# A change to a kernel

A Trainium2 kernel in raw Bass. Each change is traced through the code before it is run; then its result is given, and at the end why.

## The inputs

The reference program's inputs, by name, type and shape:

~~~text
x: float32 [32, 32, 256]
ctx_1024: float32 [32, 257, 256]
mask_1x1xSxS2_fk1: float32 [1, 1, 32, 257]
L0_xattn_Wq: float32 [256, 256]
L0_xattn_bq: float32 [256]
L0_xattn_Wk: float32 [256, 256]
L0_xattn_bk: float32 [256]
L0_xattn_Wv: float32 [256, 256]
L0_xattn_bv: float32 [256]
L0_xattn_Wo: float32 [256, 256]
L0_xattn_bo: float32 [256]
L0_attn_Wqkv: float32 [256, 768]
L0_attn_conv_w: float32 [256, 16, 4]
L0_attn_conv_b: float32 [256]
L0_attn_null_k: float32 [1, 1, 256]
L0_attn_null_v: float32 [1, 1, 256]
L0_attn_W_out: float32 [256, 256]
L0_attn_b_out: float32 [256]
L0_ffn_router_w: float32 [8, 256]
L0_ffn_w1: float32 [8, 1024, 256]
L0_ffn_b1: float32 [8, 1024]
L0_ffn_w2: float32 [8, 256, 1024]
L0_ffn_b2: float32 [8, 256]
L1_xattn_Wq: float32 [256, 256]
L1_xattn_Wk: float32 [256, 256]
L1_xattn_Wv: float32 [256, 256]
L1_xattn_Wo: float32 [256, 256]
L1_xattn_q_norm_w: float32 [16]
L1_xattn_k_norm_w: float32 [16]
L1_ffn_w_gate: float32 [256, 8]
L1_ffn_w1: float32 [8, 256, 512]
L1_ffn_w3: float32 [8, 256, 512]
L1_ffn_w2: float32 [8, 512, 256]
~~~

## The kernel

This version passes the check below. Parts that the changes do not touch are left out, as marked.

~~~python
from contextlib import ExitStack
import concourse.bass as bass
import numpy as np
from concourse import mybir
F32 = mybir.dt.float32
U32 = mybir.dt.uint32
I32 = mybir.dt.int32
ALU = mybir.AluOpType
ACT = mybir.ActivationFunctionType
AX_X = mybir.AxisListType.X
P = 128
B, T, D = 32, 32, 256
S = 257
NH, HD = 16, 16
KC = D // P
NT = B * T // P
QB = P // T
# ... lines 18 to 36 left out
C_IDENT, C_SAME, C_PAIR, C_HM1, C_HM16 = 0, 128, 160, 162, 170
C_CS, C_BD, C_KEEP, C_TOKB, C_EVEN, C_RQ, C_RK = 178, 1202, 1458, 1586, 1714, 1716, 1748
# ... lines 39 to 45 left out
NCONST = C_FIRST + 1
HG = 3
# ... lines 48 to 102 left out
def perceiver_block(nc, io, out):
    ctx = ExitStack()
    with ctx:
# ... lines 106 to 111 left out
        bank = [lower[:, i, :] for i in range(4)] + [upper[:, i, :] for i in range(4)]
        const = sb("const", [P, NCONST])
        vec = sb("vec", [P, NVEC])
        ident = const[:, C_IDENT:C_IDENT + P]
# ... lines 116 to 127 left out
        wo = [sb(f"wo{l}", [P, KC, D]) for l in range(2)]
# ... lines 129 to 136 left out
        vlast = [sb(f"vlast{l}", [P, KC, B]) for l in range(2)]
        klast = sb("klast", [P, KC, B])
        vwo = sb("vwo", [QB, NT, D])
        wo_pair = wqkv[:, :, 0:2 * D].rearrange("p c (e d) -> p c e d", e=2)
        arena = sb("arena", [P, 26000])
        class Arena:
            def __init__(self):
                self.at = 0
            def take(self, *shape):
                n = int(np.prod(shape))
                v = arena[:, self.at:self.at + n]
                self.at += n
                assert self.at <= 26000, self.at
                if len(shape) == 1:
                    return v
                names = "abcd"[:len(shape)]
                return v.rearrange(f"p ({' '.join(names)}) -> p {' '.join(names)}",
                                   **{m: s for m, s in zip(names, shape)})
# ... lines 155 to 186 left out
        ar = Arena()
        ctxb = [ar.take(KC, QS) for _ in range(2)]
        dctx = [ar.take(KC, QB, LASTKEY) for _ in range(2)]
        ktb = [ar.take(KC, S) for _ in range(2)]
        vb = [ar.take(KW2, D) for _ in range(2)]
        kraw = [[ar.take(KW2, D) for _ in range(QB)] for _ in range(2)]
        ksq = [ar.take(KW2, D) for _ in range(2)]
        kn = [ar.take(KW2, D) for _ in range(2)]
        krope = [ar.take(KW2, D) for _ in range(2)]
# ... lines 196 to 202 stand in the diff
        assert ar.at < 21024
        probT = [ar.take(KW2, 4, P) for _ in range(2)]
        parts_of = ar.take(P)
        assert ar.at < 21536
# ... lines 207 to 218 stand in the diff
        rowmax = [xsmall[:, 24 + 4 * i:28 + 4 * i] for i in range(2)]
        root_v = sb("root_v", [P, NT * NH])
        root_t = sb("root_t", [P, NT * NH])
        root_y = sb("root_y", [P, NT * NH], I32)
        qss = root_t
        qr = sb("qr", [P, NT * NH])
        rope_q = ropew[:, 0:32]
        KEYS_AHEAD = (2, 8)
# ... lines 227 to 232 stand in the diff
            pair = (n + c - k2) // 2 if isinstance(n, int) else it + (k + c - k2) // 2
            return n + c, k2, (j + by) % QB, pair
        def there(n):
            return not isinstance(n, int) or 0 <= n < NT
        def batch(n, j):
            return QB * n + j
# ... lines 239 to 243 left out
        ar = Arena()
# ... lines 245 to 259 left out
        ar = Arena()
# ... lines 261 to 265 left out
        keep = const[:, C_KEEP:C_KEEP + P]
        ar = Arena()
        HC = (H0 // P, H1 // P)
        EW = (KC * H0 + H0 // P * D, 2 * KC * H1 + H1 // P * D)
# ... lines 270 to 307 left out
        def _(sp):
            sp.dma_start(x[:, :, :], io["x"].rearrange("(t p) d -> p t d", p=P)).then_inc(x_loaded, 16)
            sp.dma_start(const[:, :], io["const"]).then_inc(const_loaded, 16)
            sp.dma_start(vec[:, :], io["vec"]).then_inc(const_loaded, 16)
            def cross_weights(l):
                for dst, src in ((wq[l], "q"), (wkv[l], "kv"), (wo[l], "o")):
                    sp.dma_start(dst[:, :, :], io[f"w{l}{src}"].rearrange("(c p) n -> p c n", p=P)).then_inc(wx_loaded[l], 16)
            cross_weights(0)
            def load_ctx(l, k, n):
                sp.dma_start(ctxb[k], io["ctxT"].rearrange("(c p) n -> p c n", p=P)[:, :, bass.ds(n * QS, QS)])\
                  .then_inc(xs[l][f"ctx{k}"], 16)
            def cross_loads(l):
                load_ctx(l, 0, 0)
                load_ctx(l, 1, 1)
                if l == 0:
# ... lines 323 to 326 left out
                    for h in range(QB):
                        sp.dma_start(negmask[T * h:T * h + T, :], io["mask"]).then_inc(mask_loaded, 16)
# ... lines 329 to 334 left out
                with sp.Fori(1, NT // 2) as it:
                    for k in range(2):
                        sp.wait_ge(xs[l]["kw"], (2 * it + k - 1) * QB * KW2)
                        sp.wait_ge(xs[l]["dc"], (2 * it + k - 1) * QB)
                        load_ctx(l, k, 2 * it + k)
            def expert_traffic(l):
                q = ms
                base = l * NTILE
                def weights(m, k):
                    e = sp.value_load(tile_expert[0:1, bass.ds(m, 1)], min_val=0, max_val=E_ - 1)
                    sp.dma_start(ew[k][:, 0:EW[l]], io[f"ew{l}"][:, bass.ds(e * EW[l], EW[l])]).then_inc(q[f"w{k}"], 16)
                    if l == 0:
                        sp.dma_start(eb1[k], io["b1"][:, bass.ds(e * (H0 // P), H0 // P)]).then_inc(q[f"w{k}"], 16)
                def tokens(m, k):
                    sp.dma_start(exs[k], xslot[l][bass.ds(m * P, P), :]).then_inc(q[f"xs{k}"], 16)
                def store(m, k):
                    sp.wait_ge(q["dnc"], base + m + 1)
                    sp.dma_start(yslot[l][bass.ds(m * P, P), :], eys[k % 2]).then_inc(q[f"ys{k % 2}"], 16)
# ... lines 353 to 377 left out
            for l in range(2):
                sp.dma_start(xslot[l].rearrange("(t p) d -> p t d", p=P),
                             zero[:, :].unsqueeze(1).to_broadcast([P, NTILE, D])).then_inc(zeroed, 16)
# ... lines 381 to 387 left out
        def after(eng, sem, value):
            if not isinstance(value, int) or value > 0:
                eng.wait_ge(sem, value)
# ... lines 391 to 422 left out
        def _(pe):
            mm = nc.tensor.matmul
# ... lines 425 to 434 left out
            def cross(l, early=False):
# ... lines 436 to 443 left out
                def last_outputs():
                    for b in range(4):
                        for t in range(2):
                            n = 2 * b + t
                            for c in range(KC):
                                ins = mm(bank[b][0:QB, t * D:t * D + D], vlast[l][:, c, QB * n:QB * n + QB], wo[l][:, c, :],
                                         start=(c == 0), stop=(c == KC - 1))
                        ins.then_inc(q["vww"], 1)
                def last_keys():
                    for c in range(KC):
                        ins = mm(bank[7][0:B, 0:D], ctxl[:, c, :], wkv[l][:, c, 0:D], start=(c == 0), stop=(c == KC - 1))
                    ins.then_inc(q["lastkeys"], 1)
                def turn_last_keys():
                    pe.wait_ge(q["lastkeys"], 5)
                    for c in range(KC):
                        ins = nc.tensor.transpose(bank[5][:, c * B:c * B + B], lraw[0:B, c * P:c * P + P], ident[0:B, 0:B])
                    ins.then_inc(q["lastkeys"], 1)
                def emptied_before(n, k, j, w, kind):
# ... lines 462 to 464 left out
                    if kind == "values" and there(n3):
                        pe.wait_ge(q["kc"], KW2 * batch(n3, j3) + w + 1)
                    elif kind != "turned" and l == 1 and there(n2):
                        pe.wait_ge(q["tc"], KW2 * batch(n2, j2) + w + 1)
                    elif not isinstance(b, int) or b >= 0:
# ... lines 470 to 472 left out
                def keys(n, k, j, it, w):
                    n2, k2, j2, pair = ahead(n, k, j, it, KEYS_AHEAD[l])
                    if not there(n2):
                        return
                    emptied_before(n, k, j, w, "keys")
                    if w == 0:
                        pe.wait_ge(q[f"ctx{k2}"], 16 * (pair + 1))
                    for c in range(KC):
                        if l == 0:
                            o, a, v = bank[6 + w][:, 0:S], wkv[l][:, c, w * P:w * P + P], ctxb[k2][:, c, j2 * S:j2 * S + S]
                        else:
                            o, a, v = bank[6 + w][:, 0:D], ctxb[k2][:, c, j2 * S + w * P:j2 * S + w * P + P], wkv[l][:, c, 0:D]
                        ins = mm(o, a, v, start=(c == 0), stop=(c == KC - 1))
                    ins.then_inc(q["kw"], 1)
                def turn_keys(n, k, j, it, w):
                    n2, k2, j2, pair = ahead(n, k, j, it, TURN_AHEAD)
                    if not there(n2):
# ... lines 490 to 492 left out
                    for c in range(KC):
                        ins = nc.tensor.transpose(bank[6 + w][:, c * P:c * P + P], krope[j2 % 2][:, w, c * P:c * P + P], ident)
                    ins.then_inc(q["tw"], 1)
                def values(n, k, j, it, w):
                    n2, k2, j2, pair = ahead(n, k, j, it, 1)
                    if not there(n2):
                        return
                    emptied_before(n, k, j, w, "values")
                    pe.wait_ge(q["dc"], batch(n2, j2) + 1)
                    for c in range(KC):
                        ins = mm(bank[6 + w][:, 0:D], dctx[k2][:, c, j2, w * P:w * P + P], wkv[l][:, c, D:2 * D],
                                 start=(c == 0), stop=(c == KC - 1))
                    ins.then_inc(q["vw"], 1)
                def scores(n, k, j, it):
                    n2, k2, j2, pair = ahead(n, k, j, it, 1)
                    if not there(n2):
                        return
                    b2 = batch(n2, j2)
                    if l == 0:
                        pe.wait_ge(q["kc"], KW2 * b2 + KW2)
                        after(pe, q["masked"], 4 * b2)
                    else:
                        pe.wait_ge(q["tc"], KW2 * b2 + KW2)
                        pe.wait_ge(q["kl"], b2 + 1)
                        after(pe, q["probs"], 4 * b2)
                    if j2 == 0:
                        pe.wait_ge(q["qbd"], KC * n2 + KC)
                    for i in range(4):
                        rows = slice(32 * i, 32 * i + 32)
                        for c in range(KC):
                            ins = mm(bank[i][64 * c:64 * c + 64, 0:S],
                                     xq[k2][rows, c, j2, :, :].rearrange("p e q -> p (e q)"), ktb[j2 % 2][rows, c, :],
                                     start=True, stop=True)
                    ins.then_inc(q["scores"], 1)
                def turns(n, k, j, it, w):
                    if not there(n):
# ... lines 529 to 532 left out
                    after(pe, q["turnc"], KW2 * b + w)
                    for i in range(4):
                        ins = nc.tensor.transpose(bank[4][:, i * P:i * P + P], prob[j % 2][:, i, w * P:w * P + P], ident)
                    ins.then_inc(q["turnw"], 1)
                def weigh(n, k, j, it):
                    if not there(n):
# ... lines 539 to 547 stand in the diff
                        for w in range(KW2):
                            for i in range(4):
                                mm(bank[5][32 * i:32 * i + 32, 64 * c:64 * c + 64],
# ... lines 551 to 574 stand in the diff
                    turn_keys(n, k, j, it, 1)
                    turns(n, k, j, it, 0)
                    keys(n, k, j, it, 0)
                    turns(n, k, j, it, 1)
                    if there(n):
                        project(n, k, j)
                    keys(n, k, j, it, 1)
                    values(n, k, j, it, 0)
                    values(n, k, j, it, 1)
                    weigh(n, k, j, it)
                def slot(n, k, j, it):
# ... lines 586 to 601 stand in the diff
                        m, h = divmod(i, 2)
                        pe.wait_ge(ln_copied, 4 * 0 + 2 * h + 2)
                        after(pe, q["qc"], i - 1)
                        for c in range(KC):
                            ins = mm(bank[4 + i % 2][:, :], wq[0][:, c, m * P:m * P + P], xnT[:, c, h * 512:h * 512 + 512],
                                     start=(c == 0), stop=(c == KC - 1))
# ... lines 608 to 620 left out
                else:
                    for t in range(NT):
                        pe.wait_ge(ln_copied, 4 * 3 + t // 2 + 1)
                        after(pe, q["qc"], t - 1)
                        for c in range(KC):
                            ins = mm(bank[4 + t % 2][:, 0:D], xnT[:, c, t * P:t * P + P], wq[1][:, c, :],
# ... lines 627 to 635 left out
                    for b in range(4):
                        for t in range(2):
                            for c in range(KC):
                                ins = nc.tensor.transpose(bank[b][:, (2 * t + c) * P:(2 * t + c + 1) * P],
                                                          xn[:, 2 * b + t, c * P:c * P + P], ident)
# ... lines 641 to 645 left out
            def fold_output():
# ... lines 647 to 649 left out
                for o in range(KC):
                    for i in range(KC):
                        ins = nc.tensor.transpose(bank[4][:, o * D + i * P:o * D + i * P + P], wout[:, i, o * P:o * P + P], ident)
                ins.then_inc(q["wow"], 1)
                for o in range(KC):
                    ins = mm(bank[7][:, 0:D], vec[:, V_BO + o:V_BO + o + 1].to_broadcast([P, P]),
                             const[:, C_CS + o * 2 * D:C_CS + o * 2 * D + D], start=(o == 0), stop=(o == KC - 1))
                ins.then_inc(q["bow"], 1)
                pe.wait_ge(q["wfc"], 1)
                for i in range(KC):
                    for o in range(KC):
                        ins = mm(bank[5 + i][:, :], woT[:, o, i * P:i * P + P],
                                 const[:, C_CS + o * 2 * D:C_CS + (o + 1) * 2 * D], start=(o == 0), stop=(o == KC - 1))
                    ins.then_inc(q["wfw"], 1)
            def self_short():
                q = selfs[0]
                def project(i):
                    m, h = ITEMS[i]
                    after(pe, q["prc"], i - 1)
                    for c in range(KC):
                        ins = mm(bank[4 + i % 2][:, :], wqkv[:, c, m * P:m * P + P], xnT[:, c, h * 512:h * 512 + 512],
                                 start=(c == 0), stop=(c == KC - 1))
                    ins.then_inc(q["prw"], 1)
                def compress(kind, c):
                    for f in range(CF):
                        ins = mm(bank[(6, 0)[kind] + c][:, 0:B * (NKEY - 1)], bdw[:, c * CF + f, :],
                                 (kT, vT)[kind][:, c, f:TOK:CF], start=(f == 0), stop=(f == CF - 1))
                    ins.then_inc(q["cvw"], 1)
                def values(n):
                    after(pe, q["vbd"], n)
                    after(pe, q["normed"], n - 1)
                    for c in range(KC):
                        ins = nc.tensor.transpose(bank[0][0:KG, c * P:c * P + P], vcT[:, c, n, :, :].rearrange("p r k -> p (r k)"),
                                                  ident)
                    ins.then_inc(q["vrw"], 1)
                def scores(n):
                    pe.wait_ge(q["kbd"], KC * (n + 1))
                    after(pe, q["masked"], n)
                    for c in range(KC):
                        ins = mm(bank[4 + c][:, 0:8 * KQ], qT[:, c, n * P:n * P + P],
                                 kbd[n % 2][:, c, :, :].rearrange("p h k -> p (h k)"), start=True, stop=True)
                    ins.then_inc(q["sw"], 1)
# ... lines 692 to 699 left out
                def weigh(n):
                    pe.wait_ge(q["ptc"], n + 1)
                    pe.wait_ge(q["vbd"], min(n + 2, NT))
                    for a in range(2 * HG):
                        at, end = HG * HD * a, min(HG * HD * (a + 1), D)
                        ins = mm(bank[0][:, D + at:D + end], scT[n % 2][0:KG, a, :], vbd[n % 2][0:KG, at:end],
                                 start=True, stop=True)
                    ins.then_inc(q["pvw"], 1)
# ... lines 708 to 761 left out
            def self_gram():
# ... lines 763 to 784 left out
                def weigh(n):
# ... lines 786 to 792 left out
                    ins.then_inc(q["pvw"], 1)
                def turn_back(n):
                    pe.wait_ge(q["outc"], n + 1)
# ... lines 796 to 809 left out
            def experts(l, s):
# ... lines 811 to 842 left out
                def hidden(m, k, it):
                    pe.wait_ge(q["xsc"], base + m + 1)
                    pe.wait_ge(q[f"w{k}"], (32 if l == 0 else 16) * (2 * l * OF[k] + it + 1))
                    for half in range(2):
# ... lines 847 to 850 left out
                        for i in range(4):
                            for c in range(KC):
                                at = c * H0 + (4 * half + i) * P if l == 0 else half * KC * H1 + c * H1 + i * P
# ... lines 854 to 856 left out
                def lower(m, k):
                    pe.wait_ge(q["upc"], 2 * base + (2 if l == 0 else 1) * (m + 1))
                    after(pe, q["dnc"], base + m - 1)
                    for i in range(nh):
                        at = EW[l] - nh * D + i * D
# ... lines 862 to 889 left out
        def _(act):
# ... lines 891 to 900 left out
            def cross(l, early=False):
                q = xs[l]
                def last_values():
                    act.wait_ge(q["lvw"], 1)
                    for m in range(KC):
                        raw = bank[6][:, m * B:m * B + B]
                        if l == 0:
                            ins = A(vlast[l][:, m, :], raw, ACT.Identity, bias=vec[:, V_BV + m:V_BV + m + 1])
                        else:
                            ins = A(vlast[l][:, m, :], raw, copy)
                    ins.then_inc(q["lvc"], 1)
                def keys(n, k, j, it, w):
                    n2, k2, j2, pair = ahead(n, k, j, it, KEYS_AHEAD[l])
                    if not there(n2):
                        return
                    b2 = batch(n2, j2)
                    act.wait_ge(q["kw"], KW2 * b2 + w + 1)
                    if l == 1:
                        after(act, q["kn"], b2 - 2 * QB + 1)
                        A(kraw[k2][j2][:, w, :], bank[6 + w][:, 0:D], copy).then_inc(q["kc"], 1)
                        return
                    after(act, q["scores"], b2 - 1)
                    A(ktb[j2 % 2][:, w, :], bank[6 + w][:, 0:S], ACT.Identity, bias=vec[:, V_BK + w:V_BK + w + 1])\
                        .then_inc(q["kc"], 1)
                def squares(n, k, j, it):
                    n2, k2, j2, pair = ahead(n, k, j, it, SUMS_AHEAD)
                    if l == 0 or not there(n2):
# ... lines 928 to 932 left out
                def turned_keys(n, k, j, it, w):
                    n2, k2, j2, pair = ahead(n, k, j, it, TURN_AHEAD)
                    if l == 0 or not there(n2):
# ... lines 936 to 938 left out
                    after(act, q["scores"], b2 - 1)
                    A(ktb[j2 % 2][:, :, w * P:w * P + P], bank[6 + w][:, 0:D].rearrange("p (c r) -> p c r", c=KC), copy)\
                        .then_inc(q["tc"], 1)
                def values(n, k, j, it, w):
                    n2, k2, j2, pair = ahead(n, k, j, it, 1)
                    if not there(n2):
                        return
                    b2 = batch(n2, j2)
                    act.wait_ge(q["vw"], KW2 * b2 + w + 1)
                    after(act, q["pvw"], b2 - 1)
                    A(vb[j2 % 2][:, w, :], bank[6 + w][:, 0:D], copy).then_inc(q["vc"], 1)
                def exps(n, k, j, it, half):
                    n2, k2, j2, pair = ahead(n, k, j, it, 1)
                    if not there(n2):
                        return
                    b2 = batch(n2, j2)
# ... lines 955 to 961 stand in the diff
                          accum_out=rowsum[j2 % 2][:, i:i + 1]).then_inc(q["probs"], 1)
                def turned(n, k, j, it):
                    if not there(n):
                        return
                    b = batch(n, j)
                    act.wait_ge(q["turnw"], KW2 * b + 1)
                    after(act, q["pvw"], b - 1)
                    A(probT[j % 2][:, 0, :, :].rearrange("p i q -> p (i q)"), bank[4][:, :], copy).then_inc(q["turnc"], 1)
                def shared(n, k, j, it):
                    if not there(n):
                        return
                    b = batch(n, j)
                    act.wait_ge(q["pvw"], b + 1)
                    A(parts_of, bank[5][:, P:2 * P], copy).then_inc(q["partc"], 1)
                def second_slot(n, k, j, it):
# ... lines 977 to 980 left out
                    keys(n, k, j, it, 0)
                    keys(n, k, j, it, 1)
                    exps(n, k, j, it, 0)
                    exps(n, k, j, it, 1)
                    values(n, k, j, it, 0)
                    values(n, k, j, it, 1)
                    shared(n, k, j, it)
                def slot(n, k, j, it):
                    if l == 1:
                        second_slot(n, k, j, it)
# ... lines 991 to 1002 stand in the diff
                        act.wait_ge(q["qw"], i + 1)
                        A(qT[:, m, h * 512:h * 512 + 512], bank[4 + i % 2][:, :], ACT.Identity,
                          bias=vec[:, V_BQ + m:V_BQ + m + 1]).then_inc(q["qc"], 1)
                    last_values()
                    slots(act, slot, -KEYS_AHEAD[l])
# ... lines 1008 to 1012 left out
                else:
# ... lines 1014 to 1018 left out
                    for b in range(4):
                        act.wait_ge(q["vww"], b + 1)
                        A(vwo[:, 2 * b:2 * b + 2, :], bank[b][0:QB, :].rearrange("j (n d) -> j n d", d=D), copy)\
# ... lines 1022 to 1037 left out
            def self_short():
# ... lines 1039 to 1043 left out
                def compressed(kind, c):
# ... lines 1045 to 1049 left out
                    else:
                        for r in range(HG):
                            ins = A(vcT[:, c, :, r, :].rearrange("p n (b k) -> p n b k", k=NKEY)[:, :, :, 1:NKEY],
                                    raw.rearrange("p (n b k) -> p n b k", b=QB, k=NKEY - 1), ACT.Identity, bias=bias)
# ... lines 1054 to 1058 left out
                def turned(n):
                    act.wait_ge(q["ptw"], n + 1)
                    after(act, q["pvw"], n - 1)
# ... lines 1062 to 1089 left out
            def self_gram():
# ... lines 1091 to 1104 left out
                def weighed(n):
                    act.wait_ge(q["pvw"], n + 1)
                    after(act, q["backw"], n - 1)
                    A(gout[n % 2].rearrange("p r q -> p (r q)"), bank[2][:, :], copy).then_inc(q["outc"], 1)
# ... lines 1109 to 1117 left out
            def experts(l):
# ... lines 1119 to 1126 left out
                def body(m, k, it, more=True):
                    if l == 0:
                        act.wait_ge(q[f"w{k}"], 32 * (it + 1))
                        for half in range(2):
                            act.wait_ge(q["upw"], 2 * m + half + 1)
                            for i in range(4):
                                c = 4 * half + i
                                ins = A(eh[k % 2][:, c, :], bank[1 + half][:, i * P:i * P + P], ACT.Gelu_apprx_tanh,
# ... lines 1135 to 1152 left out
        def _(dve):
# ... lines 1154 to 1159 left out
            def ln(s):
# ... lines 1161 to 1170 left out
                V.tensor_scalar(ln_ve[:, :], ln_mv[:, :, 1], 1e-5, None, ALU.add).then_inc(ln_var, 1)
                dve.wait_ge(ln_std, s + 1)
                mine(V.reciprocal(ln_rs[:, :], ln_sd[:, :]))
                for t in range(NT):
# ... lines 1175 to 1177 left out
                    V.tensor_scalar(to, of, ln_mv[:, t, 0:1], ln_rs[:, t:t + 1], ALU.subtract, ALU.mult).then_inc(ln_norm, 1)
            def finish(ins, q, t):
                ins.then_inc(x_ready if t == NT - 1 else q, 1)
            def cross(l, early=False):
                q = xs[l]
                def maxima(n, k, j, it, half):
                    n2, k2, j2, pair = ahead(n, k, j, it, 1)
                    if not there(n2):
# ... lines 1186 to 1188 left out
                    dve.wait_ge(q["scores"], b2 + 1)
# ... lines 1190 to 1192 left out
                    two = slice(2 * half, 2 * half + 2)
                    if l == 0:
                        V.memset(spare[:, :], 0.0)
                        for i in (2 * half, 2 * half + 1):
                            V.tensor_tensor_reduce(prob[p][:, i, :], bank[i][:, 0:S], negmask[:, :], 1.0,
                                                   float(np.finfo(np.float32).min), ALU.add, ALU.max,
                                                   rowmax[p][:, i:i + 1]).then_inc(q["masked"], 1)
                        dve.wait_ge(q["masked"], 4 * b2 + 2 * half + 2)
                        V.tensor_scalar(negmax[p][:, two], rowmax[p][:, two], -1.0, None, ALU.mult).then_inc(q["negmax"], 1)
                    else:
                        V.tensor_reduce(negmax[p][:, two], lower[:, two, 0:S], AX_X, ALU.max, negate=True)\
                         .then_inc(q["negmax"], 1)
                def shares(n, k, j, it):
                    if not there(n):
# ... lines 1207 to 1221 stand in the diff
                    b = batch(n, j)
                    dve.wait_ge(q["turnw"], KW2 * b + 2)
                    after(dve, q["pvw"], b - 1)
                    V.tensor_copy(probT[j % 2][:, 1, :, :].rearrange("p i q -> p (i q)"), bank[4][:, :]).then_inc(q["turnc"], 1)
# ... lines 1226 to 1245 stand in the diff
                    ins = V.tensor_tensor(xv, xv, bank[5][:, 0:D], ALU.add)
                    if isinstance(n, int) and n == NT - 1:
                        ins.then_inc(x_ready, 1)
                        return
                    ins.then_inc(q["xa"], 1)
                    dve.wait_ge(q["xa"], n + 1)
                    V.bn_stats(ln_stats.rearrange("p t s -> p (t s)")[:, bass.ds(n * 6, 6)],
                               x.rearrange("p t d -> p (t d)")[:, bass.ds(n * D, D)])
                def sums(n, k, j, it):
                    n2, k2, j2, pair = ahead(n, k, j, it, SUMS_AHEAD)
                    if not there(n2):
# ... lines 1257 to 1261 left out
                    V.tensor_reduce(kss[:, KW2 * j2:KW2 * j2 + KW2, :].rearrange("p w h -> p (w h)"),
                                    ksq[j2 % 2].rearrange("p w (h d) -> p (w h) d", d=HD), AX_X, ALU.add).then_inc(q["ss"], 1)
                    if j2 < QB - 1:
                        return
                    dve.wait_ge(q["ss"], b2 + 1)
                    after(dve, q["kn"], QB * n2)
# ... lines 1268 to 1272 left out
                    inv_root(flat(kr), flat(kss), QB * KW2 * NH, rooted)
                def norm(n, k, j, it):
                    n2, k2, j2, pair = ahead(n, k, j, it, NORM_AHEAD)
                    if not there(n2):
# ... lines 1277 to 1280 left out
                    V.tensor_tensor(kn[j2 % 2].rearrange("p w (h d) -> p (w h) d", d=HD),
                                    kraw[k2][j2].rearrange("p w (h d) -> p (w h) d", d=HD),
                                    kr[:, KW2 * j2:KW2 * j2 + KW2, :].rearrange("p w h -> p (w h)").unsqueeze(2)
                                    .to_broadcast([P, KW2 * NH, HD]), ALU.mult).then_inc(q["kn"], 1)
                def inv_root(dst, src, w, step, r=P):
# ... lines 1286 to 1288 left out
                    step(V.tensor_scalar(v, src, 1e-6 * HD, None, ALU.add))
                    step(V.tensor_scalar(yi, v.bitcast(I32), 1, None, ALU.logical_shift_right))
                    step(V.tensor_scalar(yi, yi, -1.0, float(0x5f3759df - 2 ** 31), ALU.mult, ALU.add))
                    for i in range(3):
                        step(V.scalar_tensor_tensor(t, v, 0.5, y, ALU.mult, ALU.mult))
                        step(V.tensor_tensor(t, t, y, ALU.mult))
                        step(V.scalar_tensor_tensor(dst if i == 2 else y, t, 1.5, y, ALU.subtract, ALU.mult))
                def second_slot(n, k, j, it):
                    n0, k0, j0, _ = ahead(n, k, j, it, -1)
                    norm(n, k, j, it)
                    if there(n0):
                        merge(n0, k0, j0)
# ... lines 1301 to 1307 stand in the diff
                def slot(n, k, j, it):
                    if l == 1:
# ... lines 1310 to 1322 stand in the diff
                    mine(V.tensor_scalar(negmask[:, :], negmask[:, :], -1e9, None, ALU.mult))
                    for t in range(NT):
                        ins = V.tensor_tensor(x[:, t, :], x[:, t, :], bo_bc[:, :], ALU.add)
                    mine(ins)
                    slots(dve, slot, -KEYS_AHEAD[l])
                elif early:
# ... lines 1329 to 1331 left out
                    mine(V.tensor_reduce(lss[0:B, :], lsq[0:B, :].rearrange("p (h d) -> p h d", d=HD), AX_X, ALU.add))
                    inv_root(lr[0:B, :], lss[0:B, :], NH, mine, B)
                    V.tensor_tensor(lsq[0:B, :].rearrange("p (h d) -> p h d", d=HD), lraw[0:B, :].rearrange("p (h d) -> p h d", d=HD),
                                    lr[0:B, :].unsqueeze(2).to_broadcast([B, NH, HD]), ALU.mult).then_inc(q["lastkeys"], 1)
                    slots(dve, slot, -KEYS_AHEAD[l], 1 - EARLY)
                    return
                else:
# ... lines 1339 to 1342 left out
                    bc = lambda v, n: v.unsqueeze(1).to_broadcast([P, NT * NH, n])
                    dve.wait_ge(q["qc"], NT)
                    mine(V.tensor_reduce(qss[:, :], h3(q1), AX_X, ALU.add))
                    inv_root(qr[:, :], qss[:, :], NT * NH, mine)
                    mine(V.tensor_tensor(h3(q0), h3(q0), qr[:, :].unsqueeze(2).to_broadcast([P, NT * NH, HD]), ALU.mult))
                    dve.wait_ge(q["rw"], 1)
                    V.tensor_tensor(h3(q1), h3(q0), bc(rope_q[:, 0:HD], HD), ALU.mult)
                    V.tensor_tensor(h3(q2)[:, :, 0:8], h3(q0)[:, :, 8:16], bc(rope_q[:, HD:HD + 8], 8), ALU.mult)
                    mine(V.tensor_tensor(h3(q2)[:, :, 8:16], h3(q0)[:, :, 0:8], bc(rope_q[:, HD + 8:2 * HD], 8), ALU.mult))
# ... lines 1352 to 1357 stand in the diff
                heads = lambda n: sc[n % 2][:, 0:NH, :]
                def values(n):
                    dve.wait_ge(q["vrw"], n + 1)
                    after(dve, q["pvw"], n - 1)
                    V.tensor_tensor(vbd[n % 2][0:KG, :], bank[0][0:KG, 0:D], const[0:KG, C_HEAD:C_HEAD + D], ALU.mult)\
                     .then_inc(q["vbd"], 1)
                def scores(n):
                    dve.wait_ge(q["sw"], n + 1)
                    after(dve, q["ptw"], n - 1)
                    V.tensor_tensor(heads(n).rearrange("p (c h) k -> p c h k", c=KC),
                                    upper[:, 0:KC, 0:8 * KQ].rearrange("p c (h k) -> p c h k", k=KQ),
                                    const[:, C_OWN:C_OWN + KQ].unsqueeze(1).unsqueeze(1).to_broadcast([P, KC, 8, KQ]), ALU.add)\
                     .then_inc(q["masked"], 1)
                    dve.wait_ge(q["masked"], n + 1)
                    mine(V.tensor_reduce(smx[:, :], heads(n), AX_X, ALU.max))
                    V.tensor_tensor(heads(n), heads(n), smx[:, :].unsqueeze(2).to_broadcast([P, NH, KQ]), ALU.subtract)\
                     .then_inc(q["sub"], 1)
                def sums(n):
                    dve.wait_ge(q["exp"], n + 1)
                    mine(V.tensor_reduce(ssum[:, :], heads(n), AX_X, ALU.add))
                    mine(V.reciprocal(srcp[:, :], ssum[:, :]))
                def norm(n):
                    dve.wait_ge(q["pvw"], n + 1)
                    after(dve, q["avw"], n - 1)
                    V.tensor_tensor(av[n % 2], bank[0][:, D:2 * D].rearrange("p (h d) -> p h d", d=HD),
                                    srcp[:, :].unsqueeze(2).to_broadcast([P, NH, HD]), ALU.mult).then_inc(q["normed"], 1)
                def added(n):
                    dve.wait_ge(q["yw"], n + 1)
                    finish(V.tensor_tensor(x[:, n, :], x[:, n, :], bank[3][:, 0:D], ALU.add), q["yc"], n)
                    if n < NT - 1:
                        dve.wait_ge(q["yc"], n + 1)
                        stats(n)
                dve.wait_ge(q["bow"], 1)
                dve.wait_ge(ln_norm, 2 * NT)
                V.scalar_tensor_tensor(x[:, :, :], bank[7][:, 0:D].unsqueeze(1).to_broadcast([P, NT, D]),
                                       const[:, C_FIRST:C_FIRST + 1], x[:, :, :], ALU.mult, ALU.add).then_inc(q["bias"], 1)
                dve.wait_ge(q["bias"], 1)
                for i in range(4):
# ... lines 1396 to 1398 left out
                    V.tensor_copy(first, vec[:, (V_NK, V_NV)[kind] + c:(V_NK, V_NV)[kind] + c + 1].unsqueeze(1)
                                  .to_broadcast([P, first.shape[1], 1])).then_inc(q["null"], 1)
                dve.wait_ge(blanked, 1)
                scores(0)
                values(0)
                for n in range(NT):
                    if n >= 2:
                        added(n - 2)
                    sums(n)
                    if n + 1 < NT:
                        scores(n + 1)
                        values(n + 1)
                    norm(n)
                added(NT - 2)
                added(NT - 1)
            def self_gram():
# ... lines 1415 to 1421 left out
                def norm(n):
                    dve.wait_ge(q["backw"], n + 1)
                    o = bank[3][:, :].rearrange("p (h e) -> p h e", e=PAD)
                    mine(V.reciprocal(srcp[:, :], o[:, :, HD]))
                    V.tensor_tensor(mixed[n % 2], o[:, :, 0:HD], srcp[:, :].unsqueeze(2).to_broadcast([P, NH, HD]), ALU.mult)\
                     .then_inc(q["normed"], 1)
                    dve.wait_ge(q["normed"], n + 1)
                    finish(V.tensor_tensor(x[:, n, :], x[:, n, :], mixed[n % 2].rearrange("p h d -> p (h d)"), ALU.add),
# ... lines 1430 to 1434 left out
                for n in range(NT):
                    for g in (0, 2):
                        dve.wait_ge(q["exp"], 4 * n + g + 1)
                        v = gram[g][n % 2]
                        V.tensor_tensor(v, v, keep.unsqueeze(1).to_broadcast([P, GH, P]), ALU.mult).then_inc(q["keptv"], 1)
# ... lines 1440 to 1444 left out
            def experts(l, s):
# ... lines 1446 to 1487 left out
                V.tensor_tensor(chosen[:, :], flat(onehot[0]), flat(onehot[1]), ALU.add).then_inc(routed, 1)
                if l == 0:
                    V.tensor_tensor(gate[:, :, :], onehot[0][:, :, :], b3(gsm[:, 2, :]), ALU.mult)
                    mine(V.tensor_tensor(lg[:, :, :], onehot[1][:, :, :], b3(gsm[:, 3, :]), ALU.mult))
                    V.tensor_tensor(gate[:, :, :], gate[:, :, :], lg[:, :, :], ALU.add).then_inc(routed, 1)
# ... lines 1493 to 1515 left out
                if l == 0:
# ... lines 1517 to 1519 left out
                    for t in range(NT):
                        dve.wait_ge(q["cwb"], t + 1)
                        V.tensor_tensor(x[:, t, :], x[:, t, :], bank[4 + t % 2][:, 0:D], ALU.add).then_inc(q["cwbc"], 1)
# ... lines 1523 to 1525 left out
                def prod(m, k):
                    if l == 1:
                        dve.wait_ge(q["silu"], m + 1)
                        dve.wait_ge(q["upw"], 2 * base + 2 * m + 2)
                        V.tensor_tensor(eh[k % 2][:, 0:nh, :].rearrange("p c q -> p (c q)"), bank[2][:, :], esilu[k % 2],
                                        ALU.mult).then_inc(q["upc"], 1)
# ... lines 1532 to 1566 left out
        def _(pool):
            G = nc.gpsimd
            own = Tally(pool_own)
            def cross(l):
                q = xs[l]
                def rope(dst, src, r, first, m, sem_name, base):
# ... lines 1573 to 1576 left out
                    G.tensor_tensor(turned[:, :, :, 0:8], of[:, :, :, 8:16], bc(HD, HD + 8), ALU.mult).then_inc(q["turned"], 1)
                    G.tensor_tensor(turned[:, :, :, 8:16], of[:, :, :, 0:8], bc(HD + 8, 2 * HD), ALU.mult).then_inc(q["turned"], 1)
                    G.tensor_tensor(straight, of, bc(0, HD), ALU.mult).then_inc(q["turned"], 1)
                    pool.wait_ge(q["turned"], 3 * base + 3)
                    G.tensor_tensor(dst, ka[0:r, 0:m, :], kb[0:r, 0:m, :], ALU.add).then_inc(q[sem_name], 1)
# ... lines 1582 to 1590 left out
                def last_column(n, k, j, it):
# ... lines 1592 to 1596 left out
                    G.tensor_copy(ktb[j2 % 2][:, :, LASTKEY:S], klast[:, :, bass.ds(b2, 1)]).then_inc(q["kl"], 1)
                def differ(n, k, j, it):
# ... lines 1599 to 1605 left out
                    G.tensor_tensor(dctx[k2][:, :, j2, :], of[:, :, 0:LASTKEY],
                                    of[:, :, LASTKEY:S].to_broadcast([P, KC, LASTKEY]), ALU.subtract).then_inc(q["dc"], 1)
                def spread(n, k, c):
                    after(pool, q["scores"], QB * (n - 1))
                    G.tensor_tensor(xq[k][:, c, :, :, :],
# ... lines 1611 to 1613 left out
                                    ALU.mult).then_inc(q["qbd"], 1)
# ... lines 1615 to 1652 left out
            def self_short():
# ... lines 1654 to 1660 left out
                G.tensor_tensor(bdw.rearrange("p a (h o) -> p a h o", o=HD),
                                cw[:, :, :].unsqueeze(2).to_broadcast([P, KC * CF, 8, HD]),
                                const[:, C_HM1:C_HM1 + 8].unsqueeze(1).unsqueeze(3).to_broadcast([P, KC * CF, 8, HD]),
                                ALU.mult).then_inc(q["bdw"], 1)
# ... lines 1665 to 1673 left out
            def self_gram():
# ... lines 1675 to 1680 left out
                for n in range(NT):
                    for g in (1, 3):
                        pool.wait_ge(q["exp"], 4 * n + g + 1)
                        v = gram[g][n % 2]
                        G.tensor_tensor(v, v, keep.unsqueeze(1).to_broadcast([P, GH, P]), ALU.mult).then_inc(q["keptg"], 1)
            def experts(l, s):
# ... lines 1687 to 1691 left out
                at = lambda i, t: bass.IndirectOffsetOnAxis(ap=slot[:, i, t:t + 1], axis=0)
# ... lines 1693 to 1745 left out
~~~

## The check

Each version is built for the chip and then run in the instruction-level simulator with its race detector on. The run must end, and the outputs must be finite and agree with the reference within bounds. A version can fail by a data race, a semaphore race, a deadlock, NaN or inf, wrong values, a read of memory that it has not written, or a refusal by the build. The simulator fills memory that was never written with NaN and refuses most reads of bytes that still belong to an earlier tile.

## Change 1, to the kernel above

~~~diff
--- before.py
+++ after.py
@@ -196,7 +196,6 @@
         ka = ar.take(KW2, D)
         kb = ar.take(KW2, D)
         lraw, lsq = ar.take(D), ar.take(D)
-        sums_at = ar.at
         kss = ar.take(QB * KW2, NH)
         kr = ar.take(QB * KW2, NH)
         lss, lr = ar.take(NH), ar.take(NH)
@@ -207,12 +206,11 @@
         ar.at = 21536
         xq = [ar.take(KC, QB, 2, T) for _ in range(2)]
         attended = [ar.take(KC, 2, P) for _ in range(2)]
+        both = attended[0]
+        joined, second = [v.rearrange("p c e q -> p (c e q)")[:, i:i + KC * P].rearrange("p (c q) -> p c q", c=KC)
+                          for v, i in ((attended[1], 0), (attended[1], KC * P))]
         prob = [ar.take(4, S) for _ in range(2)]
-        share = [ar.take(4, 32) for _ in range(2)]
         xsmall = ar.take(64)
-        ar.at = sums_at
-        pairs = ar.take(KC, 2, T)
-        merged = ar.take(KC, T)
         negmax = [xsmall[:, 4 * i:4 * i + 4] for i in range(2)]
         rowsum = [xsmall[:, 8 + 4 * i:12 + 4 * i] for i in range(2)]
         rcp = [xsmall[:, 16 + 4 * i:20 + 4 * i] for i in range(2)]
@@ -227,6 +225,7 @@
         DIFF_AHEAD = (2, 7)
         SUMS_AHEAD, NORM_AHEAD, ROPE_AHEAD, TURN_AHEAD = 7, 3, 3, 2
         EARLY = 3
+        OUT_SLOT = (2, 1)
         def ahead(n, k, j, it, by):
             c = (j + by) // QB
             k2 = (k + c) % 2
@@ -539,9 +538,9 @@
                         return
                     b = batch(n, j)
                     pe.wait_ge(q["vc"], KW2 * b + KW2)
-                    pe.wait_ge(q["share" if l == 0 else "recip"], b + 1)
+                    pe.wait_ge(q["recip"], b + 1)
                     after(pe, q["outc"], b)
-                    if j == 1:
+                    if j == OUT_SLOT[l]:
                         after(pe, q["xa"], n)
                     pe.wait_ge(q["turnc"], KW2 * b + 2)
                     for c in range(KC):
@@ -551,24 +550,28 @@
                                    vb[j % 2][:, w, c * P + 32 * i:c * P + 32 * i + 32], probT[j % 2][:, w, i, 64 * c:64 * c + 64],
                                    start=(w == 0), stop=(w == KW2 - 1))
                     for i in range(4):
-                        part = share[j % 2][:, i, :] if l == 0 else rcp[j % 2][:, i:i + 1].to_broadcast([P, 32])
-                        ins = mm(bank[5][32 * i:32 * i + 32, P:2 * P], part, ident, start=True, stop=True)
+                        ins = mm(bank[5][32 * i:32 * i + 32, P:2 * P], rcp[j % 2][:, i:i + 1].to_broadcast([P, 32]), ident,
+                                 start=True, stop=True)
                     ins.then_inc(q["pvw"], 1)
                 def project(n, k, j):
-                    if j != 1 or (isinstance(n, int) and n == 0):
+                    if j != OUT_SLOT[l] or (isinstance(n, int) and n == 0):
                         return
                     output(n - 1, k ^ 1)
                 def output(n, k):
+                    if l == 0:
+                        pe.wait_ge(q["joined"], n + 1)
+                        if not isinstance(n, int) or n + 1 < NT:
+                            pe.wait_ge(q["outc"], QB * n + QB + 2)
+                        for c in range(KC):
+                            ins = mm(bank[5][:, 0:D], joined[:, c, :], wo[l][:, c, :], start=(c == 0), stop=(c == KC - 1))
+                        ins.then_inc(q["ow"], 1)
+                        return
                     pe.wait_ge(q["outc"], QB * n + QB + (1 if not isinstance(n, int) or n + 1 < NT else 0))
                     for c in range(KC):
-                        for e in range(2 if l == 1 else 0):
+                        for e in range(2):
                             mm(bank[5][:, 0:D], attended[k][:, c, e, :], wo_pair[:, c, e, :], start=(c == 0 and e == 0), stop=False)
-                        if l == 0:
-                            ins = mm(bank[5][:, 0:D], attended[k][:, c, 0, :], wo[0][:, c, :], start=(c == 0), stop=(c == KC - 1))
-                    if l == 1:
-                        ins = mm(bank[5][:, 0:D], const[0:QB, C_TOKB:C_TOKB + P],
-                                 vwo.rearrange("j n d -> j (n d)")[:, bass.ds(n * D, D)], start=False, stop=True)
-                    ins.then_inc(q["ow"], 1)
+                    mm(bank[5][:, 0:D], const[0:QB, C_TOKB:C_TOKB + P],
+                       vwo.rearrange("j n d -> j (n d)")[:, bass.ds(n * D, D)], start=False, stop=True).then_inc(q["ow"], 1)
                 def second_slot(n, k, j, it):
                     scores(n, k, j, it)
                     turn_keys(n, k, j, it, 0)
@@ -586,16 +589,16 @@
                     if l == 1:
                         second_slot(n, k, j, it)
                         return
+                    scores(n, k, j, it)
                     turns(n, k, j, it, 0)
-                    scores(n, k, j, it)
+                    keys(n, k, j, it, 0)
+                    keys(n, k, j, it, 1)
                     if there(n):
                         project(n, k, j)
-                    keys(n, k, j, it, 0)
                     turns(n, k, j, it, 1)
-                    keys(n, k, j, it, 1)
                     values(n, k, j, it, 0)
+                    values(n, k, j, it, 1)
                     weigh(n, k, j, it)
-                    values(n, k, j, it, 1)
                 if l == 0:
                     pe.wait_ge(wx_loaded[l], 48)
                     for i in range(4):
@@ -955,7 +958,7 @@
                     act.wait_ge(q["negmax"], 2 * b2 + half + 1)
                     if half == 0:
                         after(act, q["turnw"], KW2 * (b2 - 1))
-                        after(act, q["share" if l == 0 else "recip"], b2 - 1)
+                        after(act, q["recip"], b2 - 1)
                     for i in (2 * half, 2 * half + 1):
                         src = prob[j2 % 2][:, i, :] if l == 0 else bank[i][:, 0:S]
                         A(prob[j2 % 2][:, i, :], src, ACT.Exp, bias=negmax[j2 % 2][:, i:i + 1],
@@ -991,12 +994,12 @@
                         return
                     turned(n, k, j, it)
                     keys(n, k, j, it, 0)
+                    keys(n, k, j, it, 1)
                     exps(n, k, j, it, 0)
-                    keys(n, k, j, it, 1)
                     exps(n, k, j, it, 1)
                     values(n, k, j, it, 0)
+                    values(n, k, j, it, 1)
                     shared(n, k, j, it)
-                    values(n, k, j, it, 1)
                 if l == 0:
                     for i in range(4):
                         m, h = divmod(i, 2)
@@ -1207,15 +1210,8 @@
                         return
                     b, p = batch(n, j), j % 2
                     dve.wait_ge(q["probs"], 4 * b + 4)
-                    if l == 1:
-                        after(dve, q["pvw"], b - 1)
-                        V.reciprocal(rcp[p], rowsum[p]).then_inc(q["recip"], 1)
-                        return
+                    after(dve, q["pvw"], b - 1)
                     V.reciprocal(rcp[p], rowsum[p]).then_inc(q["recip"], 1)
-                    dve.wait_ge(q["recip"], b + 1)
-                    after(dve, q["pvw"], b - 1)
-                    V.tensor_tensor(share[p], const[:, C_SAME:C_SAME + 32].unsqueeze(1).to_broadcast([P, 4, 32]),
-                                    rcp[p].unsqueeze(2).to_broadcast([P, 4, 32]), ALU.mult).then_inc(q["share"], 1)
                 def turned(n, k, j, it):
                     if not there(n):
                         return
@@ -1226,20 +1222,29 @@
                 def merge(n, k, j):
                     b = batch(n, j)
                     dve.wait_ge(q["partc"], b + 1)
+                    if l == 0:
+                        if j == 0:
+                            after(dve, q["joined"], n)
+                        V.tensor_tensor(both[:, :, :, T * j:T * j + T],
+                                        bank[5][:, 0:P].rearrange("p (c e q) -> p c e q", c=KC, e=2),
+                                        parts_of.rearrange("p (c e q) -> p c e q", c=KC, e=2), ALU.mult).then_inc(q["outc"], 1)
+                        return
                     if j == 0:
                         after(dve, q["ow"], n - 1)
-                    if l == 1:
-                        V.tensor_tensor(attended[k][:, :, :, T * j:T * j + T],
-                                        bank[5][:, 0:P].rearrange("p (c e q) -> p c e q", c=KC, e=2),
-                                        parts_of.rearrange("p (c e q) -> p c e q", c=KC, e=2), ALU.mult).then_inc(q["outc"], 1)
-                        return
-                    V.tensor_tensor(pairs.rearrange("p c e q -> p (c e q)"), bank[5][:, 0:P], parts_of, ALU.mult)\
-                     .then_inc(q["merge"], 1)
-                    dve.wait_ge(q["merge"], 2 * b + 1)
-                    V.tensor_tensor(merged, pairs[:, :, 0, :], pairs[:, :, 1, :], ALU.add).then_inc(q["merge"], 1)
-                    dve.wait_ge(q["merge"], 2 * b + 2)
-                    V.tensor_tensor(attended[k][:, :, 0, T * j:T * j + T], merged,
-                                    vlast[l][:, :, bass.ds(b, 1)].to_broadcast([P, KC, T]), ALU.add).then_inc(q["outc"], 1)
+                    V.tensor_tensor(attended[k][:, :, :, T * j:T * j + T],
+                                    bank[5][:, 0:P].rearrange("p (c e q) -> p c e q", c=KC, e=2),
+                                    parts_of.rearrange("p (c e q) -> p c e q", c=KC, e=2), ALU.mult).then_inc(q["outc"], 1)
+                def join(n):
+                    dve.wait_ge(q["outc"], QB * n + QB)
+                    after(dve, q["ow"], n)
+                    for c in range(KC):
+                        V.scalar_tensor_tensor(second[:, c, :].rearrange("p (j q) -> p j q", j=QB),
+                                               both[:, c, 1, :].rearrange("p (j q) -> p j q", j=QB), const[:, C_EVEN + 1:C_EVEN + 2],
+                                               vlast[l][:, c, bass.ds(n * QB, QB)].unsqueeze(2).to_broadcast([P, QB, T]),
+                                               ALU.mult, ALU.add).then_inc(q["half"], 1)
+                    dve.wait_ge(q["half"], KC * n + KC)
+                    V.scalar_tensor_tensor(joined, both[:, :, 0, :], const[:, C_EVEN:C_EVEN + 1], second, ALU.mult, ALU.add)\
+                     .then_inc(q["joined"], 1)
                 def added(n):
                     dve.wait_ge(q["ow"], n + 1)
                     xv = x.rearrange("p t d -> p (t d)")[:, bass.ds(n * D, D)]
@@ -1301,7 +1306,7 @@
                     maxima(n, k, j, it, 0)
                     shares(n, k, j, it)
                     maxima(n, k, j, it, 1)
-                    if j == 1 and there(n) and not (isinstance(n, int) and n == 0):
+                    if j == OUT_SLOT[l] and there(n) and not (isinstance(n, int) and n == 0):
                         added(n - 1)
                     turned(n, k, j, it)
                     sums(n, k, j, it)
@@ -1310,13 +1315,15 @@
                         second_slot(n, k, j, it)
                         return
                     n0, k0, j0, _ = ahead(n, k, j, it, -1)
+                    if j == 1 and there(n) and not (isinstance(n, int) and n == 0):
+                        join(n - 1)
                     if there(n0):
                         merge(n0, k0, j0)
-                    shares(n, k, j, it)
-                    if j == 1 and there(n) and not (isinstance(n, int) and n == 0):
-                        added(n - 1)
                     maxima(n, k, j, it, 0)
                     maxima(n, k, j, it, 1)
+                    shares(n, k, j, it)
+                    if j == OUT_SLOT[l] and there(n) and not (isinstance(n, int) and n == 0):
+                        added(n - 1)
                     turned(n, k, j, it)
                 if l == 0:
                     dve.wait_ge(mask_loaded, 16 * (QB + 1))
@@ -1352,6 +1359,8 @@
                     V.tensor_tensor(q0, q1, q2, ALU.add).then_inc(q["qrope"], 1)
                     slots(dve, slot, 1 - EARLY)
                 merge(NT - 1, 1, QB - 1)
+                if l == 0:
+                    join(NT - 1)
                 added(NT - 1)
             def self_short():
                 q = selfs[0]
~~~

### Trace

1. Hunks in order.
 - Arena: `sums_at`, `share`, `pairs` and `merged` go. `both` is `attended[0]`; `joined` and `second` are the halves of `attended[1]`. `xsmall` moves down.
 - `OUT_SLOT = (2, 1)`.
 - PE `weigh`: waits `recip`, uses `rcp` broadcast in both layers, and waits `xa` at `OUT_SLOT`. `output` for l=0 reads `joined` and waits `joined` and `outc`.
 - PE `slot`: scores first, both keys before project, both values before weigh.
 - ACT: `exps` waits `recip`; keys and values are reordered.
 - DVE: `shares` is one reciprocal; `merge` l=0 is one multiply; new `join` with semaphores `half` and `joined`; new slot order; `join(NT-1)` at the tail.

2. Space and views. From 21536: `xq` takes 2·512, `attended` 2·512, `prob` 2·1028 and `xsmall` 64, ending at 25704 of 26000. `attended[1]` has KC·2·P = 512 words, so `[0:256]` and `[256:512]` are disjoint and each reshapes to [2,128]. `both` does not touch either. This closes.

3. Arithmetic. The parts matmul gives `parts_of[32i+r, q] = rcp[q, i]`, where column q splits into (c e q'). Formerly `C_SAME` masked it, so that adding e=0 and e=1 kept the right head of each 32-row pair. Now both e products are stored, and `join` forms `both[e=1]*C_EVEN[1] + vlast`, then `both[e=0]*C_EVEN[0] + that`. Is `C_EVEN` a per-partition selector of the even and odd 16-row head? Its contents are left out. It is two columns wide (1714 to 1716), which fits one selector per head parity. The discarded products are finite sums times finite reciprocals, so a zero mask gives zero.
 `vlast[l][:, c, bass.ds(n * QB, QB)]` indexes batch QB·n+j and is broadcast over T, as the old `bass.ds(b, 1)` did. Summation over e then vlast is the same sum.

4. Legality. `merge` reads one PSUM tensor and one SBUF tensor; the Trainium skill's PSUM page allows one PSUM tensor input on VectorE. `join` works on SBUF with a [P,1] scalar, everything starting at partition 0, so the differing-quadrant hang cannot apply. `joined[:, c, :]` is a 128-column stationary operand; N = 256 fits a bank.

5. `both` and `joined` over tiles, on DVE.
 - Slot (1,0): `merge(0,3)` brings `outc` to 4.
 - Slot (1,1): `join(0)` waits `outc` 4, skips `ow` 0, writes `second` twice (`half` 2), waits 2, and writes `joined` (count 1). Then `merge(1,0)` does `after(dve, q["joined"], n)` with n=1, so `both` is not overwritten while it is read.
 - Middle, n=4: `join(3)` waits `outc` 16, `ow` 3 (output(2) has finished reading `joined`) and `half` 8. `second` was last read by the third joined op; that count was awaited by `merge(3,0)` at the value 3.
 - Last: `merge(7,3)` gives 32; `join(7)` waits `outc` 32, `ow` 7 and `half` 16, then raises `joined` to 8.
 Every read after write on DVE has its own wait, which the VectorE page's warning demands. Closed.

6. Bank 5 with the output in slot j=2. For n=1, PE `output(0)` waits `joined` 1 and `outc` 4·0+4+2 = 6. That count means `merge(1,0)` and `merge(1,1)` are done; each waited `partc`, so the ACT read of columns 128 to 255 is done too. `weigh(1,2)` comes later on the queue and waits `xa` 1, raised by `added(0)` after it reads bank 5. For n=7, `output(6)` waits 30, reachable, and `weigh(7,2)` waits `xa` 7 from `added(6)`. The final output needs only `joined` 8, which implies `outc` 32. No two engines hold bank 5 together.

7. Could those waits form a cycle? In slot (n,2) DVE first does `merge(n,1)`, which waits `partc` from ACT's preceding slot, after PE's preceding `weigh(n,1)`. That weigh needed `recip` from DVE `shares(n,1)` in slot (n,1), behind `maxima` for (n,2). That `maxima` needs `scores`, which PE now issues first in its slot. Then `project` proceeds on `outc`, `added` proceeds on `ow`, `turns` w=1 proceeds on ACT's `turnc`, and `weigh` has `recip`, `xa` and both `turnc`. No edge returns.

8. `scores` moved ahead of `turns`. In slot b it handles b+1 and waits `masked` 4(b+1), all raised by `maxima` for b in DVE slot b−1, and `kc` 2(b+1)+2 from ACT slot b−1. Both precede. Closed.

9. `maxima` moved ahead of `shares`. Does `maxima` for b+1 lose an order it had from `probs` ≥ 4b+4? It overwrites `prob`, `rowmax` and `negmax` of batch b−1. `shares(b-1)` in the previous DVE slot waited `probs` 4(b−1)+4, so those exps are complete; `turned(b-1)` waited `turnw` 2(b−1)+2, so PE has finished reading that `prob`. The order survives from the previous slot.

10. `rcp`, read now by PE. `shares(b)` does `after(dve, q["pvw"], b - 1)`: weigh(b−2), the last reader of this half, is done. `weigh(b)` waits `recip` b+1. `exps` for b2 waits `recip` b2−1 before replacing `rowsum`, so shares of b2−2 has read it.

11. Banks 6 and 7. PE order is keys0, keys1, turns1, values0, values1, weigh; per bank it stays keys then values. ACT evacuates keys0, keys1, then values0, values1, so `kc` and `vc` still rise in the order of w. ACT keys1 waits for a PE keys1 issued before `project`, so nothing before it on PE needs this slot's exps. `values` overwrites `vb[j2%2]` after `pvw` ≥ b2−1, so weigh(b2−2) is done. Part of `emptied_before` is left out; the order on each bank is unchanged. ACT `shared` comes after values1, which PE issues before weigh: no circular wait.

12. `parts_of`: ACT writes it for b after `pvw` b+1; that weigh waited `outc` b, so merge(b−1) had finished reading it. Bank 5 reuse closes by the same count.

13. Layer 1. `OUT_SLOT[1]` is 1, so `project`, `xa` and `added` stay put; `output` keeps its matmuls and the final increment; `merge` keeps `after(dve, q["ow"], n - 1)`. `attended[1]` is rewritten by the same DVE that waited `ow` 8 in `added(NT-1)`, so the layer-0 read of `joined` is over. `C_EVEN` is loaded with `const`; before `join`, DVE has waited on `outc`, whose chain runs through PE products using `ident` from that tile.

14. Removed and new semaphores. `share` and `merge` have no remaining printed waits. The creation of the `xs` names is left out, so whether `half` and `joined` exist there cannot be read. Each is incremented only by DVE and awaited at exact per-tile totals, so no other increment can meet a wait.

15. Weighing. No printed line yields a race, cycle or stale read. The riskiest new access is the single `both` buffer rewritten by `merge(n,0)`; `after(dve, q["joined"], n)` closes it, and bank 5 is closed by `pe.wait_ge(q["outc"], QB * n + QB + 2)`. What remains is unseen: the `C_EVEN` contents and the semaphore table. The forecast is a pass.

Verdict before the run: it passes the check (chance of passing: 84 in 100).

### Result

The version passed the check. It also gave the right result on a Trainium2 chip.

## Why change 1 passed

A near version failed with a data race:

~~~text
RaceCondition: Single-core race (core 0)
WRITE(arena) without proper synchronization with prior op READ(arena) which is DVE instruction #125, but this WRITE is only synchronized with DVE instructions through #124.
[cut]
~~~

From that version to this one:

~~~diff
--- before.py
+++ after.py
@@ -1224,4 +1224,6 @@
                     dve.wait_ge(q["partc"], b + 1)
                     if l == 0:
+                        if j == 0:
+                            after(dve, q["joined"], n)
                         V.tensor_tensor(both[:, :, :, T * j:T * j + T],
                                         bank[5][:, 0:P].rearrange("p (c e q) -> p c e q", c=KC, e=2),
~~~

The weakest place is the single buffer `both`. The earlier kernel wrote `attended[k]`, alternating with k, guarded at j == 0 by `after(dve, q["ow"], n - 1)`; layer 0 now refills `attended[0]` for every tile.

In slot (1,1) DVE runs `join(0)` and then `merge(1,0)`. `join` waits `half` at KC*n + KC before its last instruction, so both `second` writes, which read `both[:, c, 1, :]`, are known to be complete. The last instruction reads `both[:, :, 0, :]` and raises `joined`. Without the added lines nothing orders `merge(1,0)`, which overwrites T columns of `both`, after that read.

The near version lacks exactly `if j == 0: after(dve, q["joined"], n)`. Its message says the arena write is synchronized only through DVE #124, while the prior read of the arena is DVE #125. Likely #124 is the second `half` instruction and #125 the `joined` one; the message names neither line. With n = 1 the wait is `joined` 1, and it also orders the later merges of that tile.

The deciding rule comes from the message: DVE queue order alone does not satisfy the detector for a write after a read. The Trainium skill's VectorE page measures only a same-engine read after a write as unsafe. The near version on a chip: not run.

The trace in hindsight. The forecast was right. Step 5 decided it: it ran `join(0)` into `merge(1,0)` and closed the rewrite of `both` with `after(dve, q["joined"], n)`, the very line whose absence the near version's message punishes; step 15 named it as the riskiest access. 

Step 3 rested on the left-out contents of `C_EVEN`, and step 14 on the left-out creation of the `half` and `joined` semaphores. The correct result in the simulator and on the chip settles both. Step 11 leaned on the partly left-out `emptied_before`; the pass shows no fault there under the check.

To carry over. When a change replaces alternating buffers with one buffer that the same VectorE queue reads and then refills, check that the first refill comes after a wait that covers the last reader, or after an explicit drain, since a wait on an earlier reader such as `half` leaves the last one unordered for the race detector.
